# Moving the last chunk's cell stores past the phase barrier and prefetching the first sampling weights, with a new place for the x1 buffer

A Trainium2 kernel in raw Bass, reviewed for correctness before it was run.

## The reference

~~~python
import numpy as np
import jax
import jax.numpy as jnp
def _softmax(x, axis=-1):
    return jax.nn.softmax(x, axis=axis)
def _gelu(x):
    return jax.nn.gelu(x, approximate=True)
def _silu(x):
    return jax.nn.silu(x)
def _sigmoid(x):
    return jax.nn.sigmoid(x)
def _layernorm(x, axis=-1, eps=1e-5):
    m = jnp.mean(x, axis=axis, keepdims=True)
    v = jnp.var(x, axis=axis, keepdims=True)
    return (x - m) / jnp.sqrt(v + eps)
def _scatter_add(tgt, idx, src, axis=0):
    return tgt.at[idx].add(src)
def _segment_sum(src, seg, n):
    return jax.ops.segment_sum(src, seg, n)
kernel_name = 'mk_conv_preact_d2_conv_nchw512_8e5964'
def setup_inputs(seed: int = 0):
    np.random.seed(seed)
    _w = jnp.asarray
    def _rec_inputs():
        import jax
        import jax.numpy as jnp
        _gk = jax.random.key(seed)
        x = -0.0002928 + 1 * jax.random.normal(jax.random.fold_in(_gk, 1), (2, 512, 64, 64), jnp.float32)
        return x
    x = _rec_inputs()
    def _L0_conv_setup():
        import jax, jax.numpy as jnp
        import numpy as np
        C = 512
        G = 16
        Cg = C // G
        K = 3
        P = K * K
        PAD = 1
        STRIDE = 1
        DIL = 1
        DWK = 3
        OFFSET_SCALE = 1.0
        LN_EPS = 1e-05
        def _dcnv3_core(x, offset, mask):
            N, H, W, _ = x.shape
            Hin, Win = (H + 2 * PAD, W + 2 * PAD)
            Hout, Wout = (H, W)
            xpad = jnp.pad(x, ((0, 0), (PAD, PAD), (PAD, PAD), (0, 0)))
            base = DIL * (K - 1) // 2 + 0.5
            ref_y = (base + jnp.arange(Hout, dtype=jnp.float32) * STRIDE) / Hin
            ref_x = (base + jnp.arange(Wout, dtype=jnp.float32) * STRIDE) / Win
            ref = jnp.stack(jnp.broadcast_arrays(ref_x[None, :], ref_y[:, None]), -1)
            g1 = jnp.arange(K, dtype=jnp.float32) * DIL - DIL * (K - 1) // 2
            gxx, gyy = jnp.meshgrid(g1 / Win, g1 / Hin, indexing='ij')
            grid = jnp.stack([gxx, gyy], -1).reshape(P, 2)
            off = offset.reshape(N, Hout, Wout, G, P, 2)
            norm = jnp.array([Win, Hin], jnp.float32)
            loc = ref[None, :, :, None, None, :] + grid * OFFSET_SCALE + off * OFFSET_SCALE / norm
            px = loc[..., 0] * Win - 0.5
            py = loc[..., 1] * Hin - 0.5
            xg = xpad.reshape(N, Hin, Win, G, Cg).transpose(0, 3, 1, 2, 4).reshape(N * G, Hin, Win, Cg)
            pxg = px.transpose(0, 3, 1, 2, 4).reshape(N * G, Hout, Wout, P)
            pyg = py.transpose(0, 3, 1, 2, 4).reshape(N * G, Hout, Wout, P)
            mg = mask.transpose(0, 3, 1, 2, 4).reshape(N * G, Hout, Wout, P)
            def bilin(img, bx, by, m):
                x0 = jnp.floor(bx)
                y0 = jnp.floor(by)
                wx = (bx - x0)[..., None]
                wy = (by - y0)[..., None]
                x0i = x0.astype(jnp.int32)
                y0i = y0.astype(jnp.int32)
                def g(yy, xx):
                    valid = (yy >= 0) & (yy < Hin) & (xx >= 0) & (xx < Win)
                    v = img[jnp.clip(yy, 0, Hin - 1), jnp.clip(xx, 0, Win - 1)]
                    return v * valid[..., None]
                v00 = g(y0i, x0i)
                v01 = g(y0i, x0i + 1)
                v10 = g(y0i + 1, x0i)
                v11 = g(y0i + 1, x0i + 1)
                samp = (v00 * (1 - wx) + v01 * wx) * (1 - wy) + (v10 * (1 - wx) + v11 * wx) * wy
                return jnp.einsum('hwpc,hwp->hwc', samp, m)
            out = jax.vmap(bilin)(xg, pxg, pyg, mg)
            return out.reshape(N, G, Hout, Wout, Cg).transpose(0, 2, 3, 1, 4).reshape(N, Hout, Wout, C)
        key = jax.random.key(seed)
        ks = jax.random.split(key, 10)
        N, H, W = (2, 64, 64)
        sc = 1.0 / np.sqrt(C)
        return {'x': jax.random.normal(ks[0], (N, C, H, W), jnp.float32), 'dw_w': jax.random.normal(ks[1], (C, 1, DWK, DWK), jnp.float32) * 0.1, 'dw_b': jax.random.normal(ks[2], (C,), jnp.float32) * 0.02, 'ln_g': jnp.ones((C,), jnp.float32), 'ln_b': jnp.zeros((C,), jnp.float32), 'off_w': jax.random.normal(ks[3], (C, G * P * 2), jnp.float32) * 0.01, 'off_b': jax.random.normal(ks[4], (G * P * 2,), jnp.float32) * 0.01, 'mask_w': jax.random.normal(ks[5], (C, G * P), jnp.float32) * 0.01, 'mask_b': jnp.zeros((G * P,), jnp.float32), 'in_w': jax.random.normal(ks[6], (C, C), jnp.float32) * sc, 'in_b': jnp.zeros((C,), jnp.float32), 'out_w': jax.random.normal(ks[7], (C, C), jnp.float32) * sc, 'out_b': jnp.zeros((C,), jnp.float32)}
    _L0_conv_all = _L0_conv_setup()
    _L0_conv_in = {k: v for k, v in _L0_conv_all.items() if k in ('dw_w', 'dw_b', 'ln_g', 'ln_b', 'off_w', 'off_b', 'mask_w', 'mask_b', 'in_w', 'in_b', 'out_w', 'out_b', )}
    del _L0_conv_all
    def _L1_conv_setup():
        import jax, jax.numpy as jnp
        import numpy as np
        from jax import lax
        DN = ('NCHW', 'OIHW', 'NCHW')
        def _conv(x, w, pad):
            return lax.conv_general_dilated(x, w, (1, 1), pad, dimension_numbers=DN)
        def _bn(x, p, eps=1e-05):
            g, b, m, v = (p[0], p[1], p[2], p[3])
            scale = g / jnp.sqrt(v + eps)
            return (x - m[:, None, None]) * scale[:, None, None] + b[:, None, None]
        key = jax.random.key(seed)
        ks = jax.random.split(key, 12)
        B, C, H, W = (16, 512, 56, 56)
        mid = C // 2
        def bn_params(k):
            k1, k2, k3, k4 = jax.random.split(k, 4)
            g = 1.0 + 0.1 * jax.random.normal(k1, (mid,), jnp.float32)
            b = 0.1 * jax.random.normal(k2, (mid,), jnp.float32)
            m = 0.1 * jax.random.normal(k3, (mid,), jnp.float32)
            v = 0.5 + jax.random.uniform(k4, (mid,), jnp.float32)
            return jnp.stack([g, b, m, v])
        return {'x': jax.random.normal(ks[0], (B, C, H, W), jnp.float32), 'w_main': 0.03 * jax.random.normal(ks[1], (mid, C, 3, 3), jnp.float32), 'w_1x1': 0.05 * jax.random.normal(ks[2], (mid, C, 1, 1), jnp.float32), 'w31': 0.05 * jax.random.normal(ks[3], (mid, C, 1, 1), jnp.float32), 'bn31': bn_params(ks[4]), 'w33': 0.05 * jax.random.normal(ks[5], (mid, mid, 3, 3), jnp.float32), 'bn33': bn_params(ks[6]), 'wa1': 0.05 * jax.random.normal(ks[7], (mid, C, 1, 1), jnp.float32), 'bna1': bn_params(ks[8]), 'bna2': bn_params(ks[9]), 'fuse_weight': jnp.ones((4,), jnp.float32), 'c_score': jax.random.normal(ks[10], (2 * C,), jnp.float32)}
    _L1_conv_all = _L1_conv_setup()
    _L1_conv_in = {k: v for k, v in _L1_conv_all.items() if k in ('w_main', 'w_1x1', 'w31', 'bn31', 'w33', 'bn33', 'wa1', 'bna1', 'bna2', 'fuse_weight', 'c_score', )}
    del _L1_conv_all
    return {
        "x": x,
        "L0_conv_dw_w": _L0_conv_in["dw_w"],
        "L0_conv_dw_b": _L0_conv_in["dw_b"],
        "L0_conv_ln_g": _L0_conv_in["ln_g"],
        "L0_conv_ln_b": _L0_conv_in["ln_b"],
        "L0_conv_off_w": _L0_conv_in["off_w"],
        "L0_conv_off_b": _L0_conv_in["off_b"],
        "L0_conv_mask_w": _L0_conv_in["mask_w"],
        "L0_conv_mask_b": _L0_conv_in["mask_b"],
        "L0_conv_in_w": _L0_conv_in["in_w"],
        "L0_conv_in_b": _L0_conv_in["in_b"],
        "L0_conv_out_w": _L0_conv_in["out_w"],
        "L0_conv_out_b": _L0_conv_in["out_b"],
        "L1_conv_w_main": _L1_conv_in["w_main"],
        "L1_conv_w_1x1": _L1_conv_in["w_1x1"],
        "L1_conv_w31": _L1_conv_in["w31"],
        "L1_conv_bn31": _L1_conv_in["bn31"],
        "L1_conv_w33": _L1_conv_in["w33"],
        "L1_conv_bn33": _L1_conv_in["bn33"],
        "L1_conv_wa1": _L1_conv_in["wa1"],
        "L1_conv_bna1": _L1_conv_in["bna1"],
        "L1_conv_bna2": _L1_conv_in["bna2"],
        "L1_conv_fuse_weight": _L1_conv_in["fuse_weight"],
        "L1_conv_c_score": _L1_conv_in["c_score"],
    }
def reference(x, L0_conv_dw_w, L0_conv_dw_b, L0_conv_ln_g, L0_conv_ln_b, L0_conv_off_w, L0_conv_off_b, L0_conv_mask_w, L0_conv_mask_b, L0_conv_in_w, L0_conv_in_b, L0_conv_out_w, L0_conv_out_b, L1_conv_w_main, L1_conv_w_1x1, L1_conv_w31, L1_conv_bn31, L1_conv_w33, L1_conv_bn33, L1_conv_wa1, L1_conv_bna1, L1_conv_bna2, L1_conv_fuse_weight, L1_conv_c_score):
    import jax
    import jax.numpy as jnp
    def _L0_conv_ref(x, dw_w, dw_b, ln_g, ln_b, off_w, off_b, mask_w, mask_b, in_w, in_b, out_w, out_b):
        import jax, jax.numpy as jnp
        import numpy as np
        C = 512
        G = 16
        Cg = C // G
        K = 3
        P = K * K
        PAD = 1
        STRIDE = 1
        DIL = 1
        DWK = 3
        OFFSET_SCALE = 1.0
        LN_EPS = 1e-05
        def _dcnv3_core(x, offset, mask):
            N, H, W, _ = x.shape
            Hin, Win = (H + 2 * PAD, W + 2 * PAD)
            Hout, Wout = (H, W)
            xpad = jnp.pad(x, ((0, 0), (PAD, PAD), (PAD, PAD), (0, 0)))
            base = DIL * (K - 1) // 2 + 0.5
            ref_y = (base + jnp.arange(Hout, dtype=jnp.float32) * STRIDE) / Hin
            ref_x = (base + jnp.arange(Wout, dtype=jnp.float32) * STRIDE) / Win
            ref = jnp.stack(jnp.broadcast_arrays(ref_x[None, :], ref_y[:, None]), -1)
            g1 = jnp.arange(K, dtype=jnp.float32) * DIL - DIL * (K - 1) // 2
            gxx, gyy = jnp.meshgrid(g1 / Win, g1 / Hin, indexing='ij')
            grid = jnp.stack([gxx, gyy], -1).reshape(P, 2)
            off = offset.reshape(N, Hout, Wout, G, P, 2)
            norm = jnp.array([Win, Hin], jnp.float32)
            loc = ref[None, :, :, None, None, :] + grid * OFFSET_SCALE + off * OFFSET_SCALE / norm
            px = loc[..., 0] * Win - 0.5
            py = loc[..., 1] * Hin - 0.5
            xg = xpad.reshape(N, Hin, Win, G, Cg).transpose(0, 3, 1, 2, 4).reshape(N * G, Hin, Win, Cg)
            pxg = px.transpose(0, 3, 1, 2, 4).reshape(N * G, Hout, Wout, P)
            pyg = py.transpose(0, 3, 1, 2, 4).reshape(N * G, Hout, Wout, P)
            mg = mask.transpose(0, 3, 1, 2, 4).reshape(N * G, Hout, Wout, P)
            def bilin(img, bx, by, m):
                x0 = jnp.floor(bx)
                y0 = jnp.floor(by)
                wx = (bx - x0)[..., None]
                wy = (by - y0)[..., None]
                x0i = x0.astype(jnp.int32)
                y0i = y0.astype(jnp.int32)
                def g(yy, xx):
                    valid = (yy >= 0) & (yy < Hin) & (xx >= 0) & (xx < Win)
                    v = img[jnp.clip(yy, 0, Hin - 1), jnp.clip(xx, 0, Win - 1)]
                    return v * valid[..., None]
                v00 = g(y0i, x0i)
                v01 = g(y0i, x0i + 1)
                v10 = g(y0i + 1, x0i)
                v11 = g(y0i + 1, x0i + 1)
                samp = (v00 * (1 - wx) + v01 * wx) * (1 - wy) + (v10 * (1 - wx) + v11 * wx) * wy
                return jnp.einsum('hwpc,hwp->hwc', samp, m)
            out = jax.vmap(bilin)(xg, pxg, pyg, mg)
            return out.reshape(N, G, Hout, Wout, Cg).transpose(0, 2, 3, 1, 4).reshape(N, Hout, Wout, C)
        N, _, H, W = x.shape
        inp = jnp.transpose(x, (0, 2, 3, 1))
        xproj = inp @ in_w + in_b
        x1 = jax.lax.conv_general_dilated(x, dw_w, (1, 1), [((DWK - 1) // 2, (DWK - 1) // 2)] * 2, feature_group_count=C, dimension_numbers=('NCHW', 'OIHW', 'NCHW'))
        x1 = jnp.transpose(x1, (0, 2, 3, 1)) + dw_b
        mu = x1.mean(-1, keepdims=True)
        var = ((x1 - mu) ** 2).mean(-1, keepdims=True)
        x1 = (x1 - mu) / jnp.sqrt(var + LN_EPS) * ln_g + ln_b
        x1 = jax.nn.gelu(x1, approximate=False)
        offset = x1 @ off_w + off_b
        mask = jax.nn.softmax((x1 @ mask_w + mask_b).reshape(N, H, W, G, P), -1)
        out = _dcnv3_core(xproj, offset, mask)
        out = out @ out_w + out_b
        return jnp.transpose(out, (0, 3, 1, 2))
    def _L1_conv_ref(x, w_main, w_1x1, w31, bn31, w33, bn33, wa1, bna1, bna2, fuse_weight, c_score):
        import jax, jax.numpy as jnp
        import numpy as np
        from jax import lax
        DN = ('NCHW', 'OIHW', 'NCHW')
        def _conv(x, w, pad):
            return lax.conv_general_dilated(x, w, (1, 1), pad, dimension_numbers=DN)
        def _bn(x, p, eps=1e-05):
            g, b, m, v = (p[0], p[1], p[2], p[3])
            scale = g / jnp.sqrt(v + eps)
            return (x - m[:, None, None]) * scale[:, None, None] + b[:, None, None]
        c = x.shape[1]
        acs_main = _conv(x * fuse_weight[0], w_main, 'SAME')
        acs_1x1 = _conv(x * fuse_weight[1], w_1x1, 'VALID')
        acs_3x3 = _bn(_conv(_bn(_conv(x * fuse_weight[2], w31, 'VALID'), bn31), w33, 'SAME'), bn33)
        avg_in = _bn(_conv(x * fuse_weight[3], wa1, 'VALID'), bna1)
        pooled = lax.reduce_window(avg_in, 0.0, lax.add, (1, 1, 3, 3), (1, 1, 1, 1), [(0, 0), (0, 0), (1, 1), (1, 1)]) / 9.0
        acs_avg = _bn(pooled, bna2)
        out = jnp.concatenate([acs_main, acs_1x1, acs_3x3, acs_avg], axis=1)
        _, ind = lax.top_k(c_score, c)
        scale = jax.nn.sigmoid(c_score)[ind]
        out = out[:, ind] * scale[None, :, None, None]
        return out
    def _gn(v, G=32, eps=1e-5):
        B_, C_, H_, W_ = v.shape
        g = v.reshape(B_, G, C_ // G, H_, W_)
        m = jnp.mean(g, axis=(2, 3, 4), keepdims=True)
        s = jnp.var(g, axis=(2, 3, 4), keepdims=True)
        return ((g - m) / jnp.sqrt(s + eps)).reshape(v.shape)
    def _ln_c(v, eps=1e-6):
        m = jnp.mean(v, axis=1, keepdims=True)
        s = jnp.var(v, axis=1, keepdims=True)
        return (v - m) / jnp.sqrt(s + eps)
    def _ln_t(v, eps=1e-5):
        m = jnp.mean(v, axis=-1, keepdims=True)
        s = jnp.var(v, axis=-1, keepdims=True)
        return (v - m) / jnp.sqrt(s + eps)
    def _to_tokens(v):
        B_, C_, H_, W_ = v.shape
        return v.reshape(B_, C_, H_ * W_).transpose(0, 2, 1)
    def _from_tokens(t, like):
        B_, C_, H_, W_ = like.shape
        return t.transpose(0, 2, 1).reshape(B_, C_, H_, W_)
    x = x + _L0_conv_ref(_gn(x), L0_conv_dw_w, L0_conv_dw_b, L0_conv_ln_g, L0_conv_ln_b, L0_conv_off_w, L0_conv_off_b, L0_conv_mask_w, L0_conv_mask_b, L0_conv_in_w, L0_conv_in_b, L0_conv_out_w, L0_conv_out_b)
    x = x + _L1_conv_ref(_gn(x), L1_conv_w_main, L1_conv_w_1x1, L1_conv_w31, L1_conv_bn31, L1_conv_w33, L1_conv_bn33, L1_conv_wa1, L1_conv_bna1, L1_conv_bna2, L1_conv_fuse_weight, L1_conv_c_score)
    return x
_drawn_inputs = setup_inputs
def setup_inputs(seed=0):
    import zlib
    import numpy as np
    out = dict(_drawn_inputs(seed))
    spreads = {'L0_conv_ln_g': (1.0, 0.6),
     'L0_conv_ln_b': (0.0, 0.8),
     'L0_conv_in_b': (0.0, 0.1),
     'L0_conv_out_b': (0.0, 0.1),
     'L1_conv_fuse_weight': (1.0, 0.2)}
    factors = {'L0_conv_dw_b': 8.0, 'L0_conv_off_b': 8.0}
    for name, (base, spread) in spreads.items():
        noise = np.random.default_rng([zlib.crc32(name.encode()), seed]).standard_normal(out[name].shape)
        drawn = base * np.exp(spread * noise) if base else spread * noise
        out[name] = jnp.asarray(drawn.astype(out[name].dtype))
    for name, factor in factors.items():
        out[name] = (out[name] * factor).astype(out[name].dtype)
    return out
~~~

## The kernel before

This version passed the check below.

Parts that the change does not touch are left out, as marked.

~~~python
from contextlib import ExitStack
import concourse.bass as bass
from concourse import mybir
ALU = mybir.AluOpType
ACT = mybir.ActivationFunctionType
AX_X = mybir.AxisListType.X
F32 = mybir.dt.float32
I32 = mybir.dt.int32
IMAGES, C, SIDE = 2, 512, 64
PIXELS = SIDE * SIDE
P = 128
CT = C // P
ROWS = 8
PX = ROWS * SIDE
CHUNKS = SIDE // ROWS
PAD = SIDE + 2
MAP = PAD * PAD
GROUPS, POINTS, GC = 16, 9, 32
GP = GROUPS * POINTS
OM = 3 * GP
TILES = PX // P
KG = TILES * GROUPS
REACH = 2.0
NEAR = 5
WIN = 8
CELL = WIN * WIN * GROUPS
MARGIN = WIN // 2
BEFORE = 3
PROWS = SIDE + 7
MID = C // 2
BRANCHES, MT = 4, MID // P
TAPS = 9
DW_PE = 2
NO_ROW = 4096
GN_EPS = LN_EPS = BN_EPS = 1e-5
K_MEAN, K_GROUP, K_EYE, K_BELOW, K_ONE = 0, P, 2 * P, 3 * P, 4 * P
K_IOTA = 5 * P
K_BAND = K_IOTA + SIDE
K_INDEX = K_BAND + SIDE
K_CX = K_INDEX + 8
K_CY = K_CX + POINTS
K_SHIFT = K_CY + POINTS
K_POWER = K_SHIFT + NEAR
K_COLS = K_POWER + 1
K_LONG = K_COLS
U_MAIN, U_33 = 0, TAPS * CT
U_ONE = U_33 + TAPS * MT
U_AVG = U_ONE + CT
UNITS = U_AVG + CT
GROUPS_W = UNITS // 2
MAIN, ONE, CONV3, AVG = range(BRANCHES)
V_RANK, V_SCALE, V_BIAS, V_TSCALE, V_TBIAS, NV = 0, 1, 2, 3, 4, 5
G_AVG, G_ONE, G_MAIN, G_31, G_33, G_IMAGE = 0, 16, 32, 40, 56, 64
QUADS = 12
POW_IMAGE = CHUNKS + 2
# ... lines 56 to 69 left out
def conv_preact_program(nc, x, chan, in_w, in_b, wom, bom, out_w, w31, wmain_o, w33_o, w1_o, wa_o,
                        bn, fuse, score, score_col, consts, out):
    with ExitStack() as ctx:
        def sb(name, shape, dt=F32):
            return ctx.enter_context(nc.sbuf_tensor(name, shape, dt))
        def sem(name):
            return ctx.enter_context(nc.semaphore(name))
        def dram(name, shape):
            return nc.dram_tensor(name, shape, F32, kind="Internal").ap()
        proj_d = dram("proj_d", [PROWS, SIDE, C])
        cell_d = dram("cell_d", [PIXELS + 2 * MARGIN, CELL])
        om_d = dram("om_d", [CHUNKS, P, TILES * OM])
        samp_d = dram("samp_d", [C, PIXELS])
        mid_d = [dram(f"mid_d{n}", [C * CHUNKS, PX]) for n in range(IMAGES)]
        w_d = dram("w_d", [P, UNITS * MID])
        H = sb("H", [P, CT * MAP])
        H4 = H[:, :].rearrange("p (t y x) -> p t y x", t=CT, y=PAD)
        K = sb("K", [P, K_COLS])
# ... lines 88 to 102 left out
        spillflag = sb("spillflag", [P, BRANCHES], I32)
        small = sb("small", [P, 2, TILES * GROUPS])
        var = sb("var", [P, TILES])
        REGION = 33590
        R = sb("R", [P, REGION])
        def views(*shapes):
            at, made = 0, []
            for s in shapes:
# ... lines 111 to 126 left out
        ps = ctx.enter_context(nc.psum_tensor("ps", [P, 8, 512], F32))
        DW_BANKS = (3, 0)
# ... lines 129 to 143 left out
        dw_done, y2_done, stat_ps, musq_done, ln_done, gelu_done = (sem(s) for s in ("dw_done", "y2_done", "stat_ps", "musq_done", "ln_done", "gelu_done"))
        om_ps, om_ready, tent_done, exp_done, cell_ready = (sem(s) for s in ("om_ps", "om_ready", "tent_done", "exp_done", "cell_ready"))
        cell_zero, diag_ready, rstd_ps = sem("cell_zero"), sem("diag_ready"), sem("rstd_ps")
        dwd_ready, dw_ps, dw_sb = sem("dwd_ready"), sem("dw_ps"), sem("dw_sb")
        cell_out, row_ready = sem("cell_out"), sem("row_ready")
        om_out = sem("om_out")
        xp_ps, xp_sb, xp_out = sem("xp_ps"), sem("xp_sb"), [sem("xp_out0"), sem("xp_out1")]
        p_in = [sem(f"p_in{k}") for k in range(8)]
        cw_in = [sem(f"cw_in{k}") for k in range(4)]
        w_ready, w_free, s_free = sem("w_ready"), sem("w_free"), sem("s_free")
        outw_in, flag_ps, flag_ready, far_ready = sem("outw_in"), sem("flag_ps"), sem("flag_ready"), sem("far_ready")
        x1_in = [sem("x1_in0"), sem("x1_in1")]
        o_ps, x1_ready, x1_copied, x1_counted = sem("o_ps"), sem("x1_ready"), sem("x1_copied"), sem("x1_counted")
        x1_out = [sem("x1_out0"), sem("x1_out1")]
        l1w_in, tzero = sem("l1w_in"), sem("tzero")
        g_ps, g_free, pooled, pool_sb, job_added = (sem(s) for s in ("g_ps", "g_free", "pooled", "pool_sb", "job_added"))
        res_in = [sem(f"res_in{k}") for k in range(4)]
        res_out = [sem(f"res_out{k}") for k in range(4)]
        class Spill:
            def __init__(self, b, n):
                self.ps, self.sb, self.added, self.idx, self.rows_in, self.rows_out = (
                    sem(f"spill_{what}{b}_{n}") for what in ("ps", "sb", "added", "idx", "rows_in", "rows_out"))
        SPILLS = (MAIN, CONV3)
        spills = {(b, n): Spill(b, n) for b in SPILLS for n in range(IMAGES)}
        far_load = [sem(f"far_load{n}") for n in range(IMAGES)]
        far_step = [sem(f"far_step{n}") for n in range(IMAGES)]
        far_w = [sem(f"far_w{n}") for n in range(IMAGES)]
        far_tr = [sem(f"far_tr{n}") for n in range(IMAGES)]
        far_cp = [sem(f"far_cp{n}") for n in range(IMAGES)]
        far_mm = [sem(f"far_mm{n}") for n in range(IMAGES)]
        far_sb = [sem(f"far_sb{n}") for n in range(IMAGES)]
        far_dve = [sem(f"far_dve{n}") for n in range(IMAGES)]
        far_out = [sem(f"far_out{n}") for n in range(IMAGES)]
        FAR_STEPS = CHUNKS * TILES * GROUPS
        redo_in, redo_ps, redo_x1, redo_copied, redo_counted, redo_out = far_load, far_mm, far_sb, far_tr, far_step, far_out
        def after_far(per_step, count):
            return per_step * FAR_STEPS + count
        (wmain_sb, w33_sb, w1_sb, wa_sb, onehot, sc_row, cmp_a, cmp_b, zeros, wstage, long_iota, prep) = views(
            [2, TAPS * C], [2, TAPS * MID], [2, C], [2, C], [BRANCHES, MT, MID], [2 * C], [2 * C], [2 * C],
            [2 * C], [4, 512], [2 * C], [400])
        (in_w_sb, hc, wom_sb, bom_sb, in_b_sb, y, ge, xp, om, tents, cell, prod, diag, dwd) = views(
            [CT, C], [CT, PX], [CT, OM], [OM], [C], [CT, PX], [CT, PX], [2, C], [3, POINTS, KG],
            [2, POINTS, NEAR, KG], [2, TILES * CELL], [2, NEAR, NEAR, KG], [PX], [DW_PE, TAPS, P])
        cell_acc = cell[:, 0, :].rearrange("p (e d f) -> p e d f", e=WIN, d=WIN)
        cell_row = cell[:, 1, :].rearrange("p (k f) -> p k f", k=TILES)
        (p_ring, cw_ring, w_ring, s_buf, out_w_sb, x1_buf) = views(
            [8, C], [4, CELL], [2, SIDE, 4, GROUPS], [2, CT, PX], [CT, C], [2, CT, PX])
        (f_om, f_tx, f_ty, f_wt, f_tmp, f_x, f_col, f_out, f_pos) = views(
            [3, POINTS, KG], [POINTS, SIDE], [POINTS, SIDE], [SIDE, SIDE], [SIDE, SIDE], [SIDE // 2, GC], [512], [P], [2 * POINTS])
        (T, lw, w31_sb, rbuf, tbuf, vsum, hsum) = views(
            [MT, PAD, PAD], [UNITS, MID], [CT, MID], [4, PX], [4, PX], [ROWS, PAD], [2, PX])
        s_col = prep[:, 0:8]
        rank = prep[:, 8:16]
        chosen = prep[:, 16:24]
        place = prep[:, 24:32]
        sig = prep[:, 32:40]
        bnp = prep[:, 40:72].rearrange("p (b k o) -> p b k o", b=4, k=4)
        bnsc = prep[:, 72:80].rearrange("p (b o) -> p b o", b=4)
        bnbi = prep[:, 80:88].rearrange("p (b o) -> p b o", b=4)
        fw = prep[:, 88:92]
        pm = prep[:, 92:132].rearrange("p (b o v) -> p b o v", b=BRANCHES, o=MT)
        base8 = prep[:, 132:140]
        def led(count):
            return count + 1
        def held(eng, semaphore, value):
            eng.wait_ge(semaphore, value)
            eng.sem_inc(passed, 1)
        def barrier(eng, k):
            eng.drain().then_inc(phase_done, 1)
            eng.wait_ge(phase_done, 5 * k)
        def x1_rows(n, c):
            return bass.AP(tensor=mid_d[n].tensor, offset=c * PX, ap=[[PIXELS, P], [P * PIXELS, CT], [1, PX]])
        PH_CELLS, PH_SAMPLE, PH_FAR, PH_OUT, PH_L1 = range(5)
        def ph(n, k):
            return 2 + 5 * n + k
        block = ctx.enter_context(nc.Block())
        @block.sync
        def _(sp):
            for semaphore in (*xp_out, cell_out, *far_out, om_out):
                sp.sem_inc(semaphore, 1)
            sp.dma_start(K[:, :], consts[:, 0:K_COLS]).then_inc(const_in, 16)
            sp.dma_start(long_iota, consts[:, K_LONG:K_LONG + 2 * C]).then_inc(const_in, 16)
            sp.dma_start(chan_sb[:, :, :], chan).then_inc(const_in, 16)
            sp.dma_start(sc_row, score.partition_broadcast(P)).then_inc(score_in, 16)
            sp.dma_start(s_col, score_col).then_inc(score_in, 16)
            sp.dma_start(bnp, bn).then_inc(bn_in, 16)
            sp.dma_start(fw, fuse.partition_broadcast(P)).then_inc(bn_in, 16)
            def load_x(n):
                for t in range(CT):
                    sp.dma_start(H4[:, t, 1:SIDE + 1, 1:SIDE + 1],
                                 x[n, t * P:(t + 1) * P, :].rearrange("p (y x) -> p y x", y=SIDE)).then_inc(x_in[t], 16)
            load_x(0)
            sp.dma_start(w1_sb, w1_o.rearrange("(o p) c -> p o c", p=P)).then_inc(small_w_in, 16)
            sp.dma_start(wa_sb, wa_o.rearrange("(o p) c -> p o c", p=P)).then_inc(small_w_in, 16)
            sp.dma_start(w33_sb, w33_o.rearrange("(o p) c -> p o c", p=P)).then_inc(small_w_in, 16)
            sp.dma_start(wmain_sb, wmain_o.rearrange("(o p) c -> p o c", p=P)).then_inc(main_w_in, 16)
            sp.wait_ge(zero_ready, 1)
            for r in (*range(BEFORE), *range(SIDE + BEFORE, PROWS)):
                sp.dma_start(proj_d[r], zeros[0:SIDE, 0:C]).then_inc(zero_out, 16)
            for r in (0, PIXELS):
                sp.dma_start(cell_d[r:r + 2 * MARGIN, :], zeros[0:2 * MARGIN, 0:CELL]).then_inc(zero_out, 16)
            for g in range(GROUPS_W):
                sp.wait_ge(wp_sb, g + 1)
                sp.dma_start(w_d[:, g * 512:(g + 1) * 512], wstage[:, g % 4, :]).then_inc(wp_out[g % 4], 16)
            for k in range(4):
                sp.wait_ge(wp_out[k], 16 * len(range(k, GROUPS_W, 4)))
            sp.wait_ge(zero_out, 16 * (PROWS - SIDE + 2))
            barrier(sp, 1)
            for n in range(IMAGES):
                sp.dma_start(in_w_sb, in_w.rearrange("(t p) o -> p t o", p=P)).then_inc(l0w_in, 16)
                sp.dma_start(wom_sb, wom.rearrange("(t p) o -> p t o", p=P)).then_inc(l0w_in, 16)
                sp.dma_start(bom_sb, bom.partition_broadcast(P)).then_inc(l0w_in, 16)
                sp.dma_start(in_b_sb[0:1, :], in_b.rearrange("(a c) -> a c", a=1)).then_inc(l0w_in, 16)
                def store_projection(c, cg):
                    for k in range(TILES):
                        sp.wait_ge(xp_sb, cg * TILES + (k + 1 + 2))
                        sp.dma_start(proj_d[bass.ds(c * ROWS + (BEFORE + 2 * k), 2)].rearrange("r x c -> (r x) c"),
                                     xp[:, k % 2, :]).then_inc(xp_out[k % 2], 16)
                def store_cells(c, cg):
                    sp.wait_ge(cell_ready, led(cg + 1))
                    sp.dma_start(om_d[bass.ds(c, 1)].rearrange("a p f -> p (a f)"), om.rearrange("p a q f -> p (a q f)")).then_inc(om_out, 16)
                    for k in range(TILES):
                        sp.wait_ge(row_ready, led(cg * TILES + (k + 1)))
                        for q in range(WIN):
                            dst = bass.AP(tensor=cell_d.tensor, offset=c * (PX * CELL) + ((k * P + q + 1) * CELL + q * P),
                                          ap=[[WIN * CELL, P // WIN], [CELL, WIN], [1, P]])
                            src = cell_row[q:P - WIN + q + 1:WIN, k, :].rearrange("p (e f) -> p e f", e=WIN)
                            sp.dma_start(dst, src).then_inc(cell_out, 16)
                store_projection(0, n * CHUNKS)
                with sp.Fori(0, CHUNKS - 1) as c:
                    store_projection(c + 1, c + (n * CHUNKS + 1))
                    store_cells(c, c + n * CHUNKS)
                def load_pair(m, slot):
                    sp.dma_start(p_ring[:, slot, :], proj_d[bass.ds(m, 2)].rearrange("y x c -> (y x) c")).then_inc(p_in[slot], 16)
                for par in range(2):
                    sp.wait_ge(xp_out[par], led(16 * (n + 1) * CHUNKS * TILES // 2))
                for m in range(6):
                    load_pair(m, m)
                store_cells(CHUNKS - 1, n * CHUNKS + CHUNKS - 1)
                sp.wait_ge(cell_out, led(16 * WIN * TILES * (n + 1) * CHUNKS))
                sp.wait_ge(om_out, led(16 * (n + 1) * CHUNKS))
                barrier(sp, ph(n, PH_CELLS))
                sp.dma_start(out_w_sb, out_w.rearrange("(t p) o -> p t o", p=P)).then_inc(outw_in, 16)
                with sp.Fori(0, CHUNKS) as i:
                    for s in range(ROWS):
                        yy = i * ROWS + s
                        sp.wait_ge(w_ready, yy + (n * SIDE + 1))
                        for h in range(2):
                            src = bass.AP(tensor=cell_d.tensor, offset=yy * (SIDE * CELL) + (MARGIN * CELL + h * (P // 2)),
                                          ap=[[CELL, SIDE], [1, CELL - P // 2]])
                            sp.dma_start(cw_ring[h * SIDE:(h + 1) * SIDE, s % 4, 0:CELL - P // 2], src).then_inc(cw_in[s % 4], 16)
                        sp.wait_ge(w_free, yy + (n * SIDE + 1))
                        load_pair(yy + 6, (s + 6) % 8)
                barrier(sp, ph(n, PH_SAMPLE))
                sp.wait_ge(flag_ready, n + 1)
                flag = sp.value_load(farflag[0:1, 0:1], min_val=0, max_val=1)
                with sp.If(flag > 0):
                    with sp.Fori(0, CHUNKS) as c:
                        sp.wait_ge(far_sb[n], led(c * KG))
                        sp.dma_start(f_om.rearrange("p a q f -> p (a q f)"), om_d[bass.ds(c, 1)].rearrange("a p f -> p (a f)")).then_inc(far_load[n], 16)
                        with sp.Fori(0, TILES) as k:
                            with sp.Fori(0, GROUPS) as g:
                                it = c * KG + k * GROUPS + g
                                sp.wait_ge(far_sb[n], led(it))
                                src = bass.AP(tensor=proj_d.tensor, offset=g * GC + BEFORE * SIDE * C,
                                              ap=[[C, P], [2 * SIDE * C, SIDE // 2], [1, GC]])
                                sp.dma_start(f_x, src).then_inc(far_w[n], 16)
                                sp.wait_ge(far_sb[n], led(it + 1))
                                sp.dma_start(samp_d[bass.ds(g * GC, GC), bass.ds(c * PX + k * P, P)], f_out[0:GC, :]).then_inc(far_out[n], 16)
                                held(sp, far_out[n], led(it * 16 + 16))
                    sp.wait_ge(far_out[n], led(16 * CHUNKS * TILES * GROUPS))
                    with sp.Fori(0, CHUNKS) as c:
                        held(sp, redo_out[n], led(after_far(16, c * 16)))
                        held(sp, redo_copied[n], after_far(8, c))
                        held(sp, redo_counted[n], after_far(1, c))
                        sp.dma_start(s_buf[:, 0], samp_d[:, bass.ds(c * PX, PX)].rearrange("(t p) f -> p t f", p=P)).then_inc(redo_in[n], 16)
                        sp.dma_start(x1_buf[:, 0], x[n, :, bass.ds(c * PX, PX)].rearrange("(t p) f -> p t f", p=P)).then_inc(redo_in[n], 16)
                        held(sp, redo_x1[n], led(after_far(1, c + 1)))
                        sp.dma_start(x1_rows(n, c), x1_buf[:, 0]).then_inc(redo_out[n], 16)
                    sp.wait_ge(redo_out[n], led(after_far(16, 16 * CHUNKS)))
                barrier(sp, ph(n, PH_FAR))
                sp.dma_start(lw, w_d.rearrange("p (u f) -> p u f", u=UNITS)).then_inc(l1w_in, 16)
                sp.dma_start(w31_sb, w31.rearrange("(t p) o -> p t o", p=P)).then_inc(l1w_in, 16)
                barrier(sp, ph(n, PH_OUT))
                if n + 1 < IMAGES:
                    sp.wait_ge(g_free, n * G_IMAGE + G_33 + 4)
                    load_x(n + 1)
                barrier(sp, ph(n, PH_L1))
        @block.gpsimd
        def _(pool):
            chain = Chain(pool, pool_step)
            pool.memset(zeros, 0.0).then_inc(zero_ready, 1)
            for edge in (H4[:, :, 0, :], H4[:, :, PAD - 1, :], H4[:, :, 1:PAD - 1, 0], H4[:, :, 1:PAD - 1, PAD - 1]):
                pool.memset(edge, 0.0).then_inc(border_ready, 1)
            def inverse_root(v, width, k):
                pool.wait_ge(pow_asked, k)
                pool.tensor_tensor(v, v, K[:, K_POWER:K_POWER + 1].to_broadcast([P, width]), ALU.pow).then_inc(pow_done, 1)
            pool.wait_ge(const_in, 48)
# ... lines 342 to 344 left out
            for n in range(IMAGES):
# ... lines 346 to 363 left out
                barrier(pool, ph(n, PH_OUT))
                def gather(bm, cc, slot):
                    chain.did(pool.tensor_copy(jobidx[:, slot, :], rowidx[:, bm, :, bass.ds(cc, 1)].rearrange("p n a -> p (n a)")))
                    held(pool, pool_step, chain.base + chain.n)
                    pool.indirect_dma_start(
                        out=rbuf[:, slot, :], out_offset=None, in_=mid_d[n],
                        in_offset=bass.IndirectOffsetOnAxis(ap=jobidx[:, slot, 0:1], axis=0),
                        bounds_check=C * CHUNKS - 1, oob_is_err=False).then_inc(res_in[slot], 16)
                def scatter(slot, job):
                    held(pool, job_added, job + 5)
                    pool.indirect_dma_start(
                        out=out, out_offset=bass.IndirectOffsetOnAxis(ap=jobidx[:, slot, n:n + 1], axis=0),
                        in_=rbuf[:, slot, :], in_offset=None,
                        bounds_check=IMAGES * C * CHUNKS - 1, oob_is_err=False).then_inc(res_out[slot], 16)
                def stream(kinds, chunk_of, trips, quad0):
                    def four_jobs(i, first):
# ... lines 380 to 390 left out
                    if peeled:
                        four_jobs(0, True)
                    with pool.Fori(peeled, trips) as i:
                        chain.enter(i - peeled, 4)
                        four_jobs(i, False)
                    chain.leave(trips - peeled)
                def spill(b, quads):
# ... lines 398 to 401 left out
                    with pool.If(flag > 0):
                        with pool.Fori(0, CHUNKS // 4) as i:
                            for k in range(4):
                                pool.tensor_copy(jobidx[:, k, :], rowidx[:, b * MT + 1, :, bass.ds(i * 4 + k, 1)].rearrange("p n a -> p (n a)")).then_inc(sp_.idx, 1)
                            held(pool, sp_.idx, i * 4 + 4)
                            for k in range(4):
                                pool.indirect_dma_start(
                                    out=rbuf[:, k, :], out_offset=None, in_=mid_d[n],
                                    in_offset=bass.IndirectOffsetOnAxis(ap=jobidx[:, k, 0:1], axis=0),
                                    bounds_check=C * CHUNKS - 1, oob_is_err=False).then_inc(sp_.rows_in, 16)
                            held(pool, sp_.added, led(i * 4 + 4))
                            for k in range(4):
                                pool.indirect_dma_start(
                                    out=out, out_offset=bass.IndirectOffsetOnAxis(ap=jobidx[:, k, n:n + 1], axis=0),
                                    in_=rbuf[:, k, :], in_offset=None,
                                    bounds_check=IMAGES * C * CHUNKS - 1, oob_is_err=False).then_inc(sp_.rows_out, 16)
# ... lines 418 to 426 left out
        def _(act):
# ... lines 428 to 450 left out
            for n in range(IMAGES):
                if n:
                    normalise(2 * n + 1)
                def head(c, cg):
# ... lines 455 to 463 left out
                    for t in range(CT):
                        ins = act.activation(hc[:, t, :].rearrange("p (y x) -> p y x", y=ROWS),
                                             H4[:, t, bass.ds(c * ROWS + 1, ROWS), 1:SIDE + 1], ACT.Copy)
                    ins.then_inc(hc_ready, 1)
                    act.wait_ge(stat_ps, cg + 1)
                    act.activation(diag, ps[:, 2, 0:PX], ACT.Square).then_inc(musq_done, 1)
                    for k in range(TILES):
                        act.wait_ge(xp_ps, led(TILES * cg + k + 1))
# ... lines 472 to 476 left out
                def cells(c, cg, last):
                    act.wait_ge(om_ready, led(cg + 1))
                    act.wait_ge(cell_ready, led(cg))
                    for j in range(NEAR):
# ... lines 481 to 490 left out
                    act.wait_ge(cell_ready, led(cg + 1))
                    act.wait_ge(cell_out, led(cg * (16 * WIN * TILES)))
                    for k in range(TILES):
                        for h in range(2):
                            dst = cell_row[:, k].rearrange("p (e h t g) -> p e h t g", e=WIN, h=2, g=GROUPS)[:, :, h]
                            src = cell_acc.rearrange("p e (t h) (k g) -> p e t h k g", h=2, g=GROUPS)[:, :, :, h, k]
                            ins = act.activation(dst, src, ACT.Copy)
                        ins.then_inc(row_ready, 1)
                head(0, n * CHUNKS)
# ... lines 500 to 502 left out
                chain.leave(CHUNKS - 1)
                cells(CHUNKS - 1, n * CHUNKS + CHUNKS - 1, True)
                barrier(act, ph(n, PH_CELLS))
                def load_x_chunk(c, par, i):
                    held(act, x1_out[par], led((n * (CHUNKS // 2) + i) * 16))
                    held(act, x1_counted, c + (n * CHUNKS + 1))
                    act.dma_start(x1_buf[:, par], x[n, :, bass.ds(c * PX, PX)].rearrange("(t p) f -> p t f", p=P)).then_inc(x1_in[par], 16)
                def keep_x1(c, par):
                    act.wait_ge(x1_ready, c + (n * CHUNKS + 3))
                    for t in range(CT):
                        ins = act.activation(H4[:, t, bass.ds(c * ROWS + 1, ROWS), 1:SIDE + 1],
                                             x1_buf[:, par, t, :].rearrange("p (y x) -> p y x", y=ROWS), ACT.Copy)
                    ins.then_inc(x1_copied, 1)
                    held(act, x1_copied, c + (n * CHUNKS + 3))
                    act.dma_start(x1_rows(n, c), x1_buf[:, par]).then_inc(x1_out[par], 16)
                def collect(c, par, i, first):
                    cg = c + n * CHUNKS
                    load_x_chunk(c, par, i)
                    act.wait_ge(o_ps, cg + 1)
                    for pr in range(4):
                        act.wait_ge(w_free, cg * ROWS + 2 * pr + 4)
                        act.activation(s_buf[:, par, :, pr * P:(pr + 1) * P],
                                       ps[:, pr, :].rearrange("p (t f) -> p t f", t=CT), ACT.Copy).then_inc(s_free, 1)
                        if pr == 1 and not first:
# ... lines 527 to 538 left out
                with act.If(flag > 0):
                    with act.Fori(0, CHUNKS) as c:
                        act.wait_ge(redo_x1[n], led(after_far(1, c + 1)))
                        for t in range(CT):
                            ins = act.activation(H4[:, t, bass.ds(c * ROWS + 1, ROWS), 1:SIDE + 1],
                                                 x1_buf[:, 0, t, :].rearrange("p (y x) -> p y x", y=ROWS), ACT.Copy)
                        ins.then_inc(redo_copied[n], 1)
                barrier(act, ph(n, PH_FAR))
# ... lines 547 to 550 left out
                def to_map(prow, g0):
                    with act.Fori(0, CHUNKS // 2) as i:
                        for s in range(2):
                            for m in range(MT):
                                act.wait_ge(g_ps, i * 4 + (g0 + 2 * s + m + 1))
                                sc, bi = prow(m)
                                act.activation(T[:, m, bass.ds((i * 2 + s) * ROWS + 1, ROWS), 1:SIDE + 1],
                                               ps[:, 2 * s + m, :].rearrange("p (y x) -> p y x", y=ROWS),
                                               ACT.Identity, bias=bi, scale=sc).then_inc(g_free, 1)
                to_map(lambda m: (prm[:, AVG, m, V_TSCALE:V_TSCALE + 1], prm[:, AVG, m, V_TBIAS:V_TBIAS + 1]), gbase)
                jbase = n * 4 * QUADS
                def finish(b, m, bank, group, job, slot):
                    act.wait_ge(g_ps, group + 1)
                    act.wait_ge(job_added, job + 1)
                    act.activation(tbuf[:, slot, :], ps[:, bank, :], ACT.Identity, bias=prm[:, b, m, V_BIAS:V_BIAS + 1],
                                   scale=prm[:, b, m, V_SCALE:V_SCALE + 1]).then_inc(g_free, 1)
                with act.Fori(0, CHUNKS // 2) as i:
# ... lines 568 to 597 left out
                barrier(act, ph(n, PH_L1))
        @block.tensor
        def _(pe):
            pe.drain().then_inc(w_free, 2)
            for semaphore in (om_ps, xp_ps, *far_mm):
                pe.sem_inc(semaphore, 1)
# ... lines 604 to 607 left out
            ch = chosen.rearrange("p (b o) -> p b o", b=BRANCHES)
            pe.matmul(pc[:, :, 0], below_w, ch[:, :, 0], start=True, stop=True)
            pe.matmul(pc[:, :, 1], below_w, ch[:, :, 1], start=True, stop=False)
            pe.matmul(pc[:, :, 1], one_w, ch[:, :, 0], start=False, stop=True)
            for o in range(MT):
                ins = pe.matmul(ps[:, 7, 0:BRANCHES], one_w, ch[:, :, o], start=(o == 0), stop=(o == MT - 1))
            ins.then_inc(place_ready, 1)
            def group_mean(k):
                pe.wait_ge(ag_ready, k)
                pe.matmul(ps[:, 7, 0:2 * CT], group_w, ag[:, :, :].rearrange("p t v -> p (t v)"), start=True, stop=True).then_inc(gstat_ps, 1)
            pe.wait_ge(onehot_ready, 8)
            units = []
# ... lines 620 to 649 left out
            for n in range(IMAGES):
# ... lines 651 to 656 left out
                def depthwise(c, t):
                    for tap in range(TAPS):
                        ins = pe.matmul(ps[:, DW_BANKS[t], :], dwd[:, t, tap, :],
                                        H4[:, t, bass.ds(c * ROWS + tap // 3, ROWS), tap % 3:tap % 3 + SIDE],
                                        start=(tap == 0), stop=(tap == TAPS - 1))
                    ins.then_inc(dw_ps, 1)
                for t in range(DW_PE):
                    depthwise(0, t)
                def cells(c, cg, last):
# ... lines 666 to 672 left out
                    for k in range(TILES):
                        pe.wait_ge(xp_sb, cg * TILES + (k + 1))
                        bank = ps[:, k % 2, :]
                        for t in range(CT):
                            pe.matmul(bank, hc[:, t, k * P:(k + 1) * P], in_w_sb[:, t, :],
                                      start=(t == 0), stop=False)
                        pe.matmul(bank, one_w[0:1, :], in_b_sb[0:1, :], start=False, stop=True).then_inc(xp_ps, 1)
                    pe.wait_ge(diag_ready, cg + 1)
                    pe.matmul(ps[:, 6, 0:PX], one_w, diag, start=True, stop=True).then_inc(rstd_ps, 1)
                    if not last:
                        depthwise(c + 1, 0)
                    pe.wait_ge(gelu_done, cg * CT + CT)
                    pe.wait_ge(om_ready, led(cg))
                    for k in range(TILES):
                        for t in range(CT):
# ... lines 688 to 703 left out
                with pe.Fori(0, CHUNKS // 2) as pair:
                  for par in range(2):
                    i = pair * 2 + par
                    for s in range(ROWS):
                        yg = i * ROWS + (n * SIDE + s)
                        pr, half = s // 2, s % 2
                        if half == 0:
                            pe.wait_ge(s_free, i * 4 + (n * 4 * CHUNKS + pr + 1))
                        pe.wait_ge(w_ready, yg + 5)
                        for t in range(4):
                            slot, uses = (s + 2 * t) % 8, (s + 2 * t) // 8 + 1
                            before = n * len(range(slot, SIDE + 6, 8))
                            pe.wait_ge(p_in[slot], i * 16 + 16 * (uses + before))
                        for ct in range(CT):
                            for t in range(4):
                                slot = (s + 2 * t) % 8
                                for j in range(4):
                                    g = ct * 4 + j
                                    ins = pe.matmul(ps[j * GC:(j + 1) * GC, pr, ct * P + half * SIDE:ct * P + (half + 1) * SIDE],
                                                    p_ring[:, slot, g * GC:(g + 1) * GC], w_ring[:, s % 2, :, t, g],
                                                    start=(t == 0), stop=(t == 3))
                        ins.then_inc(w_free, 1)
                    pe.wait_ge(s_free, i * 4 + (n * 4 * CHUNKS + 4 + 4))
                    pe.wait_ge(x1_ready, i + (n * CHUNKS + 2))
                    project(s_buf[:, par], o_ps)
                pe.wait_ge(far_ready, n + 1)
                pe.wait_ge(x1_ready, (n + 1) * CHUNKS + 2)
                pe.matmul(ps[:, 6, 0:1], one_w, far[:, 0:1], start=True, stop=True).then_inc(flag_ps, 1)
                barrier(pe, ph(n, PH_SAMPLE))
                pe.wait_ge(flag_ready, n + 1)
# ... lines 734 to 812 left out
        def _(dve):
            chain = Chain(dve, dve_step)
            def step(ins):
                chain.did(ins)
                chain.wait()
            dve.drain().then_inc(w_ready, 4)
            for semaphore in (cell_ready, ln_done, om_ready, *far_cp, *far_sb, *(s_.added for s_ in spills.values())):
                dve.sem_inc(semaphore, 1)
            dve.drain().then_inc(x1_ready, 2)
# ... lines 822 to 899 left out
            for n in range(IMAGES):
# ... lines 901 to 929 left out
                def normalise_pixels(cg):
                    dve.wait_ge(rstd_ps, cg + 1)
                    dve.tensor_tensor(ge, ge, ps[:, 6, 0:PX].unsqueeze(1).to_broadcast([P, CT, PX]), ALU.mult).then_inc(ln_done, 1)
                def cells(c, cg, last):
                    dve.wait_ge(om_out, led(cg * 16))
# ... lines 935 to 944 left out
                    chain.did(dve.tensor_reduce(amax[:, bass.ds(c, 1)], om[:, 0:2].rearrange("p a q f -> p (a q f)"), AX_X, ALU.max, apply_absolute_value=True))
                    dve.tensor_tensor(logits, logits, smb, ALU.subtract).then_inc(om_ready, 1)
                    if not last:
                        depthwise(c + 1)
# ... lines 949 to 989 left out
                STEPS = TAPS * (CT - DW_PE) + TILES + 2 + 3 + 1 + POINTS + POINTS - 1 + 3 + 1
# ... lines 991 to 1015 left out
                def spread(i, s):
                    yg = i * ROWS + (n * SIDE + s)
                    dve.wait_ge(cw_in[s % 4], i * 64 + (n * CHUNKS * 64 + 32 * (s // 4 + 1)))
                    dve.wait_ge(w_free, yg + 1)
                    cw = cw_ring[:, s % 4, :].rearrange("p (q h f) -> p q h f", q=WIN, h=2)[:, :, 0, :]
                    ins = dve.tensor_tensor(
                        w_ring[:, s % 2].rearrange("p (a q) t g -> p a q (t g)", q=WIN),
                        cw.unsqueeze(1).to_broadcast([P, WIN, WIN, P // 2]),
                        band.rearrange("p (a q) -> p a q", q=WIN).unsqueeze(3).to_broadcast([P, WIN, WIN, P // 2]), ALU.mult)
                    ins.then_inc(w_ready, 1)
                def sample_chunk(c, par, i, first):
                    for s in range(ROWS):
# ... lines 1028 to 1041 left out
                with dve.If(flag > 0):
# ... lines 1043 to 1046 left out
                    INNER = 2 * 5 + 1 + 2 * POINTS - 1
                    fstep(dve.tensor_copy(f_pos[:, 0:POINTS], K[:, K_CX:K_CX + POINTS]))
                    fstep(dve.tensor_copy(f_pos[:, POINTS:2 * POINTS], K[:, K_CY:K_CY + POINTS]))
                    with dve.Fori(0, CHUNKS) as c:
                        outer = fc.base + fc.n + c * (TILES * (GROUPS * INNER + 1))
                        held(dve, far_load[n], c * 16 + 16)
                        with dve.Fori(0, TILES) as k:
# ... lines 1054 to 1087 left out
                            dve.tensor_scalar(f_pos[:, POINTS:2 * POINTS], f_pos[:, POINTS:2 * POINTS], 2.0, None, ALU.add).then_inc(far_dve[n], 1)
                            dve.wait_ge(far_dve[n], outer + k * (GROUPS * INNER + 1) + (GROUPS * INNER + 1))
                    with dve.Fori(0, CHUNKS) as c:
                        dve.wait_ge(redo_ps[n], led(after_far(8, c + 1)))
# ... lines 1092 to 1098 left out
                barrier(dve, ph(n, PH_OUT))
                def add_residual(slot, quad, ready, count):
                    dve.wait_ge(ready, count)
                    dve.wait_ge(res_in[slot], quad * 16 + 16)
                    dve.tensor_tensor(rbuf[:, slot, :], rbuf[:, slot, :], tbuf[:, slot, :], ALU.add).then_inc(job_added, 1)
                dve.wait_ge(g_free, n * G_IMAGE + 16 + 4)
                with dve.Fori(0, CHUNKS) as c:
# ... lines 1106 to 1155 left out
def kernel(**inputs):
# ... lines 1157 to 1193 left out
    for name, v in arrays.items():
        feeds[f"in_{name}"] = np.ascontiguousarray(v)
        args.append(nc.dram_tensor(f"in_{name}", v.shape, mybir.dt.from_np(v.dtype), kind="ExternalInput").ap())
    out = nc.dram_tensor("out_0", [IMAGES * C * CHUNKS, PX], F32, kind="ExternalOutput").ap()
# ... lines 1198 to 1201 left out
~~~

## The change

The change shortens the seam between the cell phase and the sampling phase of each image. The first four rows of sampling weights are loaded into `cw_ring` as soon as their cells are in DRAM and the memory under the ring is free. The last chunk's cell stores are issued after the `PH_CELLS` barrier, so that they overlap the first sampled rows. `x1_buf` moves behind a filler view so that `cell_row` stays intact while those stores read it.

~~~diff
--- before.py
+++ after.py
@@ -185,10 +185,10 @@
             [CT, C], [CT, PX], [CT, OM], [OM], [C], [CT, PX], [CT, PX], [2, C], [3, POINTS, KG],
             [2, POINTS, NEAR, KG], [2, TILES * CELL], [2, NEAR, NEAR, KG], [PX], [DW_PE, TAPS, P])
         cell_acc = cell[:, 0, :].rearrange("p (e d f) -> p e d f", e=WIN, d=WIN)
         cell_row = cell[:, 1, :].rearrange("p (k f) -> p k f", k=TILES)
-        (p_ring, cw_ring, w_ring, s_buf, out_w_sb, x1_buf) = views(
-            [8, C], [4, CELL], [2, SIDE, 4, GROUPS], [2, CT, PX], [CT, C], [2, CT, PX])
+        (p_ring, cw_ring, w_ring, s_buf, out_w_sb, clear_of_cell_row, x1_buf) = views(
+            [8, C], [4, CELL], [2, SIDE, 4, GROUPS], [2, CT, PX], [CT, C], [5200], [2, CT, PX])
         (f_om, f_tx, f_ty, f_wt, f_tmp, f_x, f_col, f_out, f_pos) = views(
             [3, POINTS, KG], [POINTS, SIDE], [POINTS, SIDE], [SIDE, SIDE], [SIDE, SIDE], [SIDE // 2, GC], [512], [P], [2 * POINTS])
         (T, lw, w31_sb, rbuf, tbuf, vsum, hsum) = views(
             [MT, PAD, PAD], [UNITS, MID], [CT, MID], [4, PX], [4, PX], [ROWS, PAD], [2, PX])
@@ -258,43 +258,57 @@
                     for k in range(TILES):
                         sp.wait_ge(xp_sb, cg * TILES + (k + 1 + 2))
                         sp.dma_start(proj_d[bass.ds(c * ROWS + (BEFORE + 2 * k), 2)].rearrange("r x c -> (r x) c"),
                                      xp[:, k % 2, :]).then_inc(xp_out[k % 2], 16)
-                def store_cells(c, cg):
+                def store_offsets(c, cg):
                     sp.wait_ge(cell_ready, led(cg + 1))
                     sp.dma_start(om_d[bass.ds(c, 1)].rearrange("a p f -> p (a f)"), om.rearrange("p a q f -> p (a q f)")).then_inc(om_out, 16)
+                def store_cells(c, cg):
                     for k in range(TILES):
                         sp.wait_ge(row_ready, led(cg * TILES + (k + 1)))
                         for q in range(WIN):
                             dst = bass.AP(tensor=cell_d.tensor, offset=c * (PX * CELL) + ((k * P + q + 1) * CELL + q * P),
                                           ap=[[WIN * CELL, P // WIN], [CELL, WIN], [1, P]])
                             src = cell_row[q:P - WIN + q + 1:WIN, k, :].rearrange("p (e f) -> p e f", e=WIN)
                             sp.dma_start(dst, src).then_inc(cell_out, 16)
+                def load_pair(m, slot):
+                    sp.dma_start(p_ring[:, slot, :], proj_d[bass.ds(m, 2)].rearrange("y x c -> (y x) c")).then_inc(p_in[slot], 16)
+                def load_weights(yy, s):
+                    for h in range(2):
+                        src = bass.AP(tensor=cell_d.tensor, offset=yy * (SIDE * CELL) + (MARGIN * CELL + h * (P // 2)),
+                                      ap=[[CELL, SIDE], [1, CELL - P // 2]])
+                        sp.dma_start(cw_ring[h * SIDE:(h + 1) * SIDE, s % 4, 0:CELL - P // 2], src).then_inc(cw_in[s % 4], 16)
+                def feed(i, s, weights):
+                    yy = i * ROWS + s
+                    if weights:
+                        sp.wait_ge(w_ready, yy + (n * SIDE + 1))
+                        load_weights(yy, s)
+                    sp.wait_ge(w_free, yy + (n * SIDE + 1))
+                    load_pair(yy + 6, (s + 6) % 8)
                 store_projection(0, n * CHUNKS)
                 with sp.Fori(0, CHUNKS - 1) as c:
                     store_projection(c + 1, c + (n * CHUNKS + 1))
+                    store_offsets(c, c + n * CHUNKS)
                     store_cells(c, c + n * CHUNKS)
-                def load_pair(m, slot):
-                    sp.dma_start(p_ring[:, slot, :], proj_d[bass.ds(m, 2)].rearrange("y x c -> (y x) c")).then_inc(p_in[slot], 16)
                 for par in range(2):
                     sp.wait_ge(xp_out[par], led(16 * (n + 1) * CHUNKS * TILES // 2))
                 for m in range(6):
                     load_pair(m, m)
-                store_cells(CHUNKS - 1, n * CHUNKS + CHUNKS - 1)
-                sp.wait_ge(cell_out, led(16 * WIN * TILES * (n + 1) * CHUNKS))
+                sp.wait_ge(om_ready, led((n + 1) * CHUNKS))
+                sp.wait_ge(cell_out, led(16 * WIN * TILES * ((n + 1) * CHUNKS - 1)))
+                for s in range(4):
+                    load_weights(s, s)
+                store_offsets(CHUNKS - 1, (n + 1) * CHUNKS - 1)
                 sp.wait_ge(om_out, led(16 * (n + 1) * CHUNKS))
                 barrier(sp, ph(n, PH_CELLS))
+                store_cells(CHUNKS - 1, (n + 1) * CHUNKS - 1)
                 sp.dma_start(out_w_sb, out_w.rearrange("(t p) o -> p t o", p=P)).then_inc(outw_in, 16)
-                with sp.Fori(0, CHUNKS) as i:
+                for s in range(ROWS):
+                    feed(0, s, s >= 4)
+                sp.wait_ge(cell_out, led(16 * WIN * TILES * (n + 1) * CHUNKS))
+                with sp.Fori(1, CHUNKS) as i:
                     for s in range(ROWS):
-                        yy = i * ROWS + s
-                        sp.wait_ge(w_ready, yy + (n * SIDE + 1))
-                        for h in range(2):
-                            src = bass.AP(tensor=cell_d.tensor, offset=yy * (SIDE * CELL) + (MARGIN * CELL + h * (P // 2)),
-                                          ap=[[CELL, SIDE], [1, CELL - P // 2]])
-                            sp.dma_start(cw_ring[h * SIDE:(h + 1) * SIDE, s % 4, 0:CELL - P // 2], src).then_inc(cw_in[s % 4], 16)
-                        sp.wait_ge(w_free, yy + (n * SIDE + 1))
-                        load_pair(yy + 6, (s + 6) % 8)
+                        feed(i, s, True)
                 barrier(sp, ph(n, PH_SAMPLE))
                 sp.wait_ge(flag_ready, n + 1)
                 flag = sp.value_load(farflag[0:1, 0:1], min_val=0, max_val=1)
                 with sp.If(flag > 0):
~~~

## The check

The check is the build for the chip, then a run in the instruction-level simulator with its race detector on. The run must end, and the outputs must be finite and agree with the reference within bounds. The ways it can end:

A. it passes
B. a data race: two accesses to the same memory (SBUF, PSUM or DRAM) that nothing orders, a PSUM bank conflict among them
C. a semaphore race: a wait that different increments can meet, or an increment or clear that is not ordered with a wait and can change what the wait sees
D. deadlock or hang: instructions wait on each other for ever, whether the build finds the cycle, the simulator stops, or the run times out
E. NaN or inf turns up in an output or on the way
F. wrong values: finite, but they differ from the reference by more than the check allows
G. a read of memory that was never written or still holds another tile's data, or an access out of bounds
H. the build refuses the kernel: no space, an operand or instruction that the hardware rules do not allow, or a check of the builder such as low-precision accumulation
I. the chip stops the program with an error

## The review, before the run

**Layout of R (fp32 elements per partition).**
- Cell phase: `wom_sb` 4096–5824, `bom_sb` to 6256, `in_b_sb` to 6768, `y` to 8816, `ge` to 10864, `xp` to 11888, `om` to 13616, `tents` to 19376. Then `cell_acc` to 23472, `cell_row` to 27568, `prod` to 30768, `diag` to 31280, `dwd` to 33584.
- Sampling phase: `p_ring` 0–4096, `cw_ring` to 8192, `w_ring` to 16384, `s_buf` to 20480, `out_w_sb` to 22528, filler to 27728, `x1_buf` to 31824. This fits in `REGION = 33590`.

**Late read of `cell_row`.** `store_cells(CHUNKS - 1, ...)` now runs after the barrier and reads 23472–27568. No sampling view other than the filler covers that range. ACT's writes are ordered by `row_ready`. The next image's ACT writes wait for `cell_out` at `led(cg * 512)`, which includes these stores. Before the second sampling trip SP waits for the full `cell_out`, so the far and L1 phases cannot overtake them.

**Early write of `cw_ring`.** The four slots cover parts of 4096–8128, over `wom_sb`, `bom_sb`, `in_b_sb` and the front of `y`. SP waits `om_ready >= led((n+1)*CHUNKS)`, that is 9 and then 17.
- DVE starts that semaphore at 1 and adds one per chunk, after the logits subtraction.
- That point follows the last chunk's offset matmuls on PE, which follow gelu and the projection matmuls. The bias add feeding the logits also precedes it.
- `depthwise(c + 1)` is skipped when `last`, so `y` is not rewritten.
- The dropped `w_ready` wait for rows 0–3 is covered in image 1 by the barriers in between.

**`cell_d` contents.** A pixel p writes rows p+1 to p+8. Rows yy 0–3 read cell rows 4–259, needing pixels up to 258, all in chunk 0. The wait `512 * ((n+1)*8 - 1)` plus one covers chunks 0–6 exactly, because SP has not yet issued chunk 7. The first trip reads up to row 515, while chunk 7 writes rows 3585–4103, so the two are disjoint. The full wait stands before trip 6, the first to need chunk 7.

**Semaphore counts.** Each `cw_in` slot still gets 16 rows × 2 DMAs × 16 = 512 per image, matching DVE's `n * CHUNKS * 64`. Slot 0 is reloaded for row 4 only at `w_ready >= 5`, after spread 0. Pair loads remain 6 + 64.

**Deadlock.** Chunk 7's `om_ready` needs `om_out` only through chunk 6, which the loop has issued. ACT's final rows need `cell_out` only through chunk 6. After the barrier, rows 0 and 1 get slots 6 and 7 on the initial `w_free` of 2. Row 2 needs slot 0, reloaded once row 0 has finished. Nothing waits in a circle.

**`om`.** It lies under `w_ring`, and `om_out` is still waited for before the barrier.

**`x1_buf` against later views.** It now lies over `tbuf`, `vsum` and `hsum` instead of `lw` and `w31_sb`. L1 uses those after `PH_OUT`. The old place already required x1 traffic to end before the `lw` load that follows `PH_FAR`. The redo path uses `x1_buf[:, 0]` and waits for `redo_out`.

**Shapes and build.** `feed(0, s, ...)` uses plain integers. `Fori` with a non-zero start is already used by the pool stream. The unwritten columns 960–1023 of `cw_ring` are not read by `spread`. No PSUM access or arithmetic changes.

**Least trusted place.** `x1_buf[:, 1]` ends at 31824 and covers 31280–31824 of `dwd`, the first 544 elements of its tile 0. No other phase's view reached `dwd` before: L1 ends at 31256. If `dwd` were built only once, image 1's depthwise convolution would use x1 data and be wrong without any race. The builder of `dwd` is not shown. It is declared as a cell-phase view in the shared region rather than as its own tensor, which suggests a rebuild per image, but no visible line closes this.

Chances: A 0.68, B 0.11, C 0.03, D 0.03, E 0.01, F 0.11, G 0.01, H 0.01, I 0.01.

Forecast: A.

## The result

The version passed the check.

## Which parts matter

Each of these was run through the same check:

- the change without its part at lines 275 to 277 (from `store_cells(c, c + n * CHUNKS)`) of the kernel before: deadlocked ("DeadlockException: Deadlock detected! / simulate(): machine quiescent with 6 timeline(s) still parked — deadlock: /   core 0 I-1509: parked on SemWait { wait: SyncWait { sync_type: semaphore, id: 134, ant_name: Some("pow_asked"), wait_mode: sem_ge_reg, wait_value: None, wait_reg: Some("Pool_tmp_1506") }, receive_overhead_ns: 35 }")
- the change without its part at lines 282 to 296 (from `store_cells(CHUNKS - 1, n * CHUNKS + CHUNKS - 1)`) of the kernel before: deadlocked ("DeadlockException: Deadlock detected! / simulate(): machine quiescent with 5 timeline(s) still parked — deadlock: /   core 0 I-1457: parked on SemWait { wait: SyncWait { sync_type: semaphore, id: 100, ant_name: Some("phase_done"), wait_mode: sem_ge_imm, wait_value: Some(10), wait_reg: None }, receive_overhead_ns: 8 }")

## Why

**What the runs decide.** The split of `store_offsets` from `store_cells` only works if both new call sites exist.

- Without the part at lines 275 to 277, the loop stores cells but no offsets, so `om_out` keeps its starting value of 1.
  - SP's only remaining `store_offsets` comes after the loop. Inside the loop SP needs `row_ready` for chunk 1, which needs `cell_ready` from DVE's `cells`.
  - DVE enters `cells` for chunk 1 and waits first at `dve.wait_ge(om_out, led(cg * 16))`, that is 17. So DVE waits for SP and SP waits for DVE. The printed line shows only Pool on `pow_asked`; what raises that semaphore is in lines left out.
- Without the part at lines 282 to 296, the old tail stores chunk 7's cells but not its offsets.
  - `om_out` then ends image 0 at 1 + 7 × 16 = 113. SP's wait for `led(128)` = 129 stands before its `PH_CELLS` barrier, so SP never signals there.
  - The printed waiter wants `phase_done` at 10, which is 5 × `ph(0, PH_CELLS)`.

**Early writes to `cw_ring`.** It covers 4096–8192, over `wom_sb`, `bom_sb`, `in_b_sb` and part of `y`. `sp.wait_ge(om_ready, led((n + 1) * CHUNKS))` wants 9, then 17. DVE adds one per chunk to a start of 1, after the logits subtraction, so the value is reached only in the last chunk. Dropping `led` would let chunk 6 satisfy the wait while chunk 7 may still use those weights (not run).

**Early reads of `cell_d`.** Each `store_cells` adds 4 × 8 × 16 = 512. The wait `led(16 * WIN * TILES * ((n + 1) * CHUNKS - 1))` is 3585 in image 0, exactly what the start of 1 and chunks 0–6 give. Chunk 7 is not issued yet, so no later DMA can fill the count. The DMA page of the Trainium skill says that a shared count can be met early by a later transfer; issuing chunk 7 before this wait would open that (not run).

**First trip beside chunk 7's stores.** Rows 0–7 read `cell_d` rows 4–515, and chunk 7 writes from row 3585. The first row to need chunk 7 is yy = 55, and the full `cell_out` wait stands before trip 1.

**Late reads of `cell_row`.** It occupies 23472–27568. The filler moves `x1_buf` from 22528 to 27728, 160 elements clear. A filler under 5040 would let `load_x_chunk` overwrite cells still being stored (not run). Image 1's writer waits on `cell_out` at 4097, which includes the late stores.

**Dropped `w_ready` waits.** DVE starts `w_ready` at 4, so rows 0–3 passed at once in image 0. In image 1 they wanted 65–68, and image 0 leaves 68. Row 4 keeps its wait for 5, which follows the spread of row 0 from slot 0.

**Not settled.** `x1_buf[:, 1]` now covers the first 544 elements of `dwd`. The pass makes it very likely that `dwd` is rebuilt for image 1, but those lines are left out. No run removed the filler, the `om_ready` wait or the early `cell_out` wait on its own.

## On a chip

No chip run is shown. The first trip's loads run beside chunk 7's stores to the same DRAM tensor; the DMA page of the Trainium skill says that sharing a queue does not order two DMAs, so safety there rests on the disjoint rows worked out from the code. How much time the overlap saves on a chip is not shown.

## The review in hindsight

The forecast was right. What decided it was the address layout together with "covers chunks 0–6 exactly, because SP has not yet issued chunk 7": that closed the early read, and the row ranges 4–515 against 3585–4103 closed the overlap of the first trip.

Naming `dwd` as the least trusted place was sound. No visible line closes it, and the pass now makes a rebuild per image very likely.

There are two small flaws. The review says `x1_buf` lies over `tbuf`, `vsum` and `hsum` "instead of `lw` and `w31_sb`", but the old place ran to 26624 and also covered `rbuf` from 25608. The conclusion stands.

The paragraph "Semaphore counts" totals `cw_in` and the pair loads but not `om_out`. Its eight increments per image now come from seven calls in the loop and one in the tail, and both runs with a part left out broke exactly there. The review touches it through "needs `om_out` only through chunk 6, which the loop has issued" and through "`om_out` is still waited for before the barrier", but does not recount it.

## What to carry to other kernels

When a helper that raises a semaphore is split in two, recount that semaphore over every call site: each of the two call-site parts left out here ended in deadlock. When a wait is moved ahead of later DMAs on the same semaphore, check that its value is exactly what the DMAs issued so far can give, since the DMA page of the Trainium skill warns that later transfers can fill the count.
